# Gated recurrence, normalised residuals, dense and routed expert feed-forward layers

A Trainium2 kernel in raw Bass, and a series of changes to it. Each change is traced through the code, then its result is given.

The kernel walks the tokens in groups of 512, two groups to a sequence, as a software pipeline: in one step each engine works on group `now`, on `nxt` and on `far`. PE does the transposes and the split-precision matmuls into `psT`, `psA`, `psH` and `psY`; ACT rounds most high parts and applies the activations; DVE forms most low parts, statistics, scan and routing slots; gpsimd normalises, adds residuals and scatters rows to `xbuf`. A second phase runs the eight experts over `xbuf`, and gpsimd scatters their results to `out` by the token id kept in column `D` of each row. Buffers indexed by `v` alternate with the parity of the group or expert. All order between engines comes from counting semaphores, with `cnt` and `landed` giving the count for a group.

## The inputs

The reference program's inputs, by name, type and shape:

~~~text
L0_attn_x: float32 [16, 1024, 256]
L0_attn_Wg: float32 [256, 256]
L0_attn_bg: float32 [256]
L0_attn_Wo: float32 [256, 256]
L0_attn_bo: float32 [256]
L0_ffn_router_w: float32 [256, 8]
L0_ffn_router_b: float32 [8]
L0_ffn_w1: float32 [8, 256, 1024]
L0_ffn_b1: float32 [8, 1024]
L0_ffn_w2: float32 [8, 1024, 256]
L0_ffn_b2: float32 [8, 256]
L0_ffn_ow1: float32 [256, 1024]
L0_ffn_ob1: float32 [1024]
L0_ffn_ow2: float32 [1024, 256]
L0_ffn_ob2: float32 [256]
~~~

## The kernel

This version passes the check below. Parts that the changes do not touch are left out, as marked.

~~~python
from contextlib import ExitStack
import concourse.bass as bass
from concourse import mybir
ALU = mybir.AluOpType
ACT = mybir.ActivationFunctionType
F32 = mybir.dt.float32
F32R = mybir.dt.float32r
BF16 = mybir.dt.bfloat16
I32 = mybir.dt.int32
AX_X = mybir.AxisListType.X
P = 128
D = 256
DC = D // P
H = 1024
HC = H // P
E = 8
C = 320
TG = 4
GT = TG * P
ROW = D + 1
PITCH = 260
ET = -(-C // P)
EPS = 1e-5
NOWHERE = 1.0e6
TIE = 2.0 ** -25
def grp(i, u, k):
    return i + (u + k) // 2, (u + k) % 2
def cnt(g, n, k):
    return g[0] * (2 * n) + (g[1] * n + k)
def landed(g, n=1):
    return g[0] * (16 * n) + 16 * n
def live(g, n):
    return not isinstance(g[0], int) or 0 <= 2 * g[0] + g[1] < n
def sandwich_kernel(nc, x, Wg, bg, Wo, bo, router_w, router_b, w1, b1, w2, b2, ow1, ob1, ow2, ob2, out):
    B, L, _ = x.shape
    N = B * L
    NG = N // GT
    assert L == 2 * GT and Wg.shape == (D, D) and w1.shape == (E, D, H)
    out_rows = out.rearrange("b l d -> (b l) d")
    with ExitStack() as ctx:
        def sb(name, shape, dt=F32):
            return ctx.enter_context(nc.sbuf_tensor(name, shape, dt))
        def sem(name):
            return ctx.enter_context(nc.semaphore(name))
        def sems(name):
            return [sem(f"{name}{v}") for v in range(2)]
        xbuf = nc.dram_tensor("xbuf", [E * C, ROW], F32).ap()
# ... lines 48 to 62 left out
        BG = OB1 + HC
        ident = sb("ident", [P, P])
        upto = sb("upto", [P, P], BF16)
        ones = sb("ones", [P, P], BF16)
        first = sb("first", [P, E])
        row0 = sb("row0", [P, E])
        mhalf = sb("mhalf", [P, TG])
        zrow = sb("zrow", [P, ROW])
        id_int = sb("id_int", [P, 2, TG], I32)
        xin = [sb(f"xin{v}", [P, TG, D]) for v in range(2)]
        tok = sb("tok", [P, TG, D])
        xnT = sb("xnT", [P, DC, GT])
        xnT_hi = sb("xnT_hi", [P, DC, GT], F32R)
        xnT_lo = sb("xnT_lo", [P, DC, GT], F32R)
        keep = sb("keep", [P, DC, GT])
        hst = [sb(f"hst{v}", [P, DC, GT]) for v in range(2)]
        hst_hi = sb("hst_hi", [P, DC, GT], F32R)
        hst_lo = sb("hst_lo", [P, DC, GT], F32R)
        att = sb("att", [P, TG, D])
        x1 = [sb(f"x1_{v}", [P, TG, PITCH]) for v in range(2)]
        tok2 = sb("tok2", [P, TG, D])
        xfT_hi = sb("xfT_hi", [P, DC, GT], F32R)
# ... lines 85 to 88 left out
        ysb = sb("ysb", [P, TG, D])
        outt = [sb(f"outt{v}", [P, TG, D]) for v in range(2)]
        st = [sb(f"st{k}", [P, TG, 6]) for k in range(4)]
        mv = [sb(f"mv{k}", [P, TG, 2]) for k in range(4)]
# ... lines 93 to 105 left out
        idx = [sb(f"idx{v}", [P, TG], I32) for v in range(2)]
        oidx = [sb(f"oidx{v}", [P, ET], I32) for v in range(2)]
        psT = ctx.enter_context(nc.psum_tensor("psT", [P, DC, GT], F32))
        psA = ctx.enter_context(nc.psum_tensor("psA", [P, 2, GT], F32))
        psH = ctx.enter_context(nc.psum_tensor("psH", [P, 2, GT], F32))
        psY = ctx.enter_context(nc.psum_tensor("psY", [P, 2, GT], F32))
        psA_t = psA[:].rearrange("p a (t d) -> p (a t) d", d=D)
        psY_t = psY[:].rearrange("p a (t d) -> p (a t) d", d=D)
        logits = psT[:, 0, 0:TG * 2 * E].rearrange("p (t e) -> p t e", t=TG)
        ranks = psT[:, 1, 0:TG * E].rearrange("p (t e) -> p t e", t=TG)
        s_x_in = sems("s_x_in")
        s_xbuf0 = sem("s_xbuf0")
        s_w = {n: sem(f"s_w_{n}") for n in ("wg", "wo", "rw", "ow", "bias", "bcast")}
        s_const = sem("s_const")
        s_held = sem("s_held")
        s_held_v = sem("s_held_v")
        s_pc = sem("s_pc")
        s_id = sem("s_id")
        s_bias_z = sem("s_bias_z")
        s_wT = sem("s_wT")
        s_wT_hi = sem("s_wT_hi")
        s_wT_lo = sem("s_wT_lo")
        s_rw_hi = sem("s_rw_hi")
        s_rw_lo = sem("s_rw_lo")
        s_ow_hi = sem("s_ow_hi")
        s_ow_lo = sem("s_ow_lo")
        s_biasT = sem("s_biasT")
        s_st = [sem(f"s_st{k}") for k in range(4)]
        s_ag = [sem(f"s_ag{k}") for k in range(4)]
        s_ve = [sem(f"s_ve{k}") for k in range(4)]
        s_rs = [sem(f"s_rs{k}") for k in range(4)]
        s_nm = [sem(f"s_nm{k}") for k in range(4)]
        s_tok = sem("s_tok")
        s_T0 = sem("s_T0")
        s_xn_hi = sem("s_xn_hi")
        s_xn_lo = sem("s_xn_lo")
        s_gate = sem("s_gate")
        s_keep = sem("s_keep")
        s_ngx = sem("s_ngx")
        s_scan = sem("s_scan")
        s_h_hi = sem("s_h_hi")
        s_h_lo = sem("s_h_lo")
        s_wo = sem("s_wo")
        s_att = sem("s_att")
        s_u = sem("s_u")
# ... lines 151 to 158 left out
        s_rank = sem("s_rank")
        s_sl = sem("s_sl")
        s_idx = sem("s_idx")
        s_seen = sem("s_seen")
# ... lines 163 to 169 left out
        s_z = sem("s_z")
        s_out = sem("s_out")
        s_st_out = sems("s_st_out")
        s_we = [sems(f"s_we{m}_") for m in (1, 2)]
        s_we_hi = sem("s_we_hi")
# ... lines 175 to 180 left out
        def stage_w1():
            return stage[:, 0, :].rearrange("p (c h) -> p c h", c=DC)
        def stage_w2():
            return stage[:, 1, :].rearrange("p (c d) -> p c d", c=HC)
        @block.sync
        def _(sp):
            def load(g):
                i, v = g
                sp.dma_start(xin[v][:], x[i, v * GT:(v + 1) * GT, :].rearrange("(t p) d -> p t d", p=P))\
                    .then_inc(s_x_in[v], 16)
            load((0, 0))
            wg_raw = outt[0][:, 0:DC, :]
            wo_raw = outt[1][:, 0:DC, :]
            sp.dma_start(wg_raw, Wg.rearrange("(c p) d -> p c d", p=P)).then_inc(s_w["wg"], 16)
            sp.wait_ge(s_bias_z, 1)
            sp.dma_start(bias_rows[0:OB1, :], b1.rearrange("e (j p) -> (e j) p", p=P)).then_inc(s_w["bias"], 16)
            sp.dma_start(bias_rows[OB1:BG, :], ob1.rearrange("(j p) -> j p", p=P)).then_inc(s_w["bias"], 16)
# ... lines 198 to 205 left out
            sp.dma_start(b2_b[:], b2.partition_broadcast(P)).then_inc(s_w["bcast"], 16)
            sp.wait_ge(s_const, 1)
            sp.dma_start(xbuf.rearrange("(n p) c -> p n c", p=P),
                         zrow[:].unsqueeze(1).to_broadcast([P, E * C // P, ROW])).then_inc(s_xbuf0, 16)
            def load_weights(e):
                i, v = e
                ei = i * 2 + v
                sp.dma_start(stage_w1(), w1[ei].rearrange("(c p) h -> p c h", p=P)).then_inc(s_we[0][v], 16)
                sp.dma_start(stage_w2(), w2[ei].rearrange("(c p) d -> p c d", p=P)).then_inc(s_we[1][v], 16)
            def step(i, u):
                now, nxt, far = grp(i, u, 0), grp(i, u, 1), grp(i, u, 3)
                if live(far, NG):
                    sp.wait_ge(s_x1, cnt(nxt, 1, 1))
                    load(far)
                if live(now, NG):
                    sp.wait_ge(s_out, cnt(now, 1, 1))
                    sp.dma_start(out[now[0], now[1] * GT:(now[1] + 1) * GT, :].rearrange("(t p) d -> p t d", p=P),
                                 outt[now[1]][:]).then_inc(s_st_out[now[1]], 16)
            step(-1, 1)
            sp.wait_ge(s_ow_hi, 4)
            sp.wait_ge(s_ow_lo, 4)
            load_weights((0, 0))
            for u in range(2):
                step(0, u)
            with sp.Fori(1, NG // 2 - 2) as i:
                for u in range(2):
                    step(i, u)
            for u in range(4):
                step(*grp(NG // 2 - 2, u, 0))
            def load_rows(e):
                i, v = e
                ei = i * 2 + v
                rows = xbuf.rearrange("(e c) w -> e c w", c=C)[ei]
                full = (C // P) * P
                sp.dma_start(x1[v][:, 0:C // P, 0:ROW], rows[0:full].rearrange("(t p) c -> p t c", p=P))\
                    .then_inc(s_xe[v], 16)
                sp.dma_start(x1[v][0:C - full, C // P, 0:ROW], rows[full:C]).then_inc(s_xe[v], 16)
# ... lines 243 to 247 left out
            sp.wait_ge(s_we_lo, 8)
            load_weights((0, 1))
            def estep(i, u):
                now, nxt, far = grp(i, u, 0), grp(i, u, 1), grp(i, u, 2)
                if live(far, E):
                    sp.wait_ge(s_we_hi, cnt(nxt, 8, 8))
                    sp.wait_ge(s_we_lo, cnt(nxt, 8, 8))
                    load_weights(far)
                    sp.wait_ge(s_out, cnt(now, 1, 1) + NG)
                    load_rows(far)
            for u in range(2):
                estep(0, u)
            with sp.Fori(1, E // 2 - 1) as i:
                for u in range(2):
                    estep(i, u)
        @block.gpsimd
        def _(pool):
            pool.memset(ident[:], 0.0).then_inc(s_pc, 1)
            pool.memset(upto[:], 1.0).then_inc(s_pc, 1)
# ... lines 267 to 276 left out
            pool.iota(row0[:], pattern=[[C, E]], base=-1, channel_multiplier=0, allow_small_or_imprecise_dtypes=True)
            pool.iota(id_int[:], pattern=[[GT, 2], [P, TG]], base=0, channel_multiplier=1).then_inc(s_const, 1)
            pool.wait_ge(s_const, 1)
            for v in range(2):
                pool.tensor_copy(x1[v][:, :, D:ROW], id_int[:, v, :].unsqueeze(2)).then_inc(s_id, 1)
            def deviation(k, g, n, extra=0):
                pool.wait_ge(s_ve[k], cnt(g, 1, 1) + extra)
                pool.tensor_tensor(rstd[k][:, 0:n], veps[k][:, 0:n], mhalf[:, 0:n], ALU.pow).then_inc(s_rs[k], 1)
                pool.wait_ge(s_rs[k], cnt(g, 1, 1) + extra)
                pool.tensor_tensor(nmr[k][:, 0:n], nmean[k][:, 0:n], rstd[k][:, 0:n], ALU.mult).then_inc(s_nm[k], 1)
            def norm0(g):
                i, v = g
                deviation(0, g, TG)
                pool.wait_ge(s_nm[0], cnt(g, 1, 1))
                pool.wait_ge(s_T0, cnt(g, 2, 0))
                pool.sem_inc(s_held, 1)
                for t in range(TG):
                    last = pool.tensor_scalar(tok[:, t, :], xin[v][:, t, :], rstd[0][:, t:t + 1], nmr[0][:, t:t + 1],
                                              ALU.mult, ALU.add)
                last.then_inc(s_tok, 1)
            def dispatch(g):
                i, v = g
                pool.wait_ge(s_idx, cnt(g, 1, 1))
                pool.sem_inc(s_held, 1)
                for t in range(TG):
                    pool.indirect_dma_start(out=xbuf, out_offset=bass.IndirectOffsetOnAxis(idx[v][:, t:t + 1], 0),
                                            in_=x1[v][:, t, 0:ROW], in_offset=None, bounds_check=E * C - 1,
                                            oob_is_err=False).then_inc(s_scat[v], 16)
            def residual1(g):
                i, v = g
                deviation(1, g, TG)
                if live(grp(i, v, -2), NG):
                    pool.wait_ge(s_scat[v], landed(grp(i, v, -2), TG))
                    pool.sem_inc(s_held, 1)
                    pool.tensor_scalar(x1[v][:, :, D:ROW], x1[v][:, :, D:ROW], float(2 * GT), None, ALU.add)\
                        .then_inc(s_id, 1)
                pool.wait_ge(s_u, cnt(g, 1, 1))
                pool.tensor_tensor(x1[v][:, :, 0:D], att[:], xin[v][:], ALU.add).then_inc(s_x1, 1)
            def norm2(g, n, base=0):
                i, v = g
                deviation(2, g, n, base)
                pool.wait_ge(s_nm[2], cnt(g, 1, 1) + base)
                pool.wait_ge(s_T1, cnt(g, 2, 0) + 2 * base)
                pool.sem_inc(s_held, 1)
                for t in range(n):
                    last = pool.tensor_scalar(tok2[:, t, :], x1[v][:, t, 0:D], rstd[2][:, t:t + 1],
                                              nmr[2][:, t:t + 1], ALU.mult, ALU.add)
                last.then_inc(s_tok2, 1)
            def state_lo(g):
                i, v = g
                pool.wait_ge(s_wo, cnt(g, 2, 0))
                for c in range(DC):
                    pool.wait_ge(s_h_hi, cnt(g, 2, c + 1))
                    pool.tensor_tensor(hst_lo[:, c, :], hst[v][:, c, :], hst_hi[:, c, :].bitcast(F32), ALU.subtract)\
                        .then_inc(s_h_lo, 1)
            def step(i, u):
                now, nxt, far = grp(i, u, 0), grp(i, u, 1), grp(i, u, 2)
                if live(now, NG):
                    if isinstance(i, int) and i == 0 and u == 0:
                        pool.wait_ge(s_xbuf0, 16)
                    dispatch(now)
                if live(far, NG):
                    norm0(far)
                if live(nxt, NG):
                    residual1(nxt)
                    norm2(nxt, TG)
                if live(far, NG):
                    state_lo(far)
                if live(now, NG):
                    residual2(now)
            def residual2(g):
                i, v = g
                deviation(3, g, TG)
                pool.wait_ge(s_z, cnt(g, 1, 1))
                if live(grp(i, v, -2), NG):
                    pool.wait_ge(s_st_out[v], landed(grp(i, v, -2)))
                pool.tensor_tensor(outt[v][:], ysb[:], x1[v][:, :, 0:D], ALU.add).then_inc(s_out, 1)
            def weights_hi(e, j):
                i, v = e
                m, q = j // 4, j % 4
                if q == 0:
                    pool.wait_ge(s_we[m][v], landed(e))
                    pool.sem_inc(s_held, 1)
                dst = (W1, W2)[m][v][0][:].rearrange("p a b -> p (a b)")
                pool.tensor_copy(dst[:, q * 512:(q + 1) * 512], stage[:, m, q * 512:(q + 1) * 512])\
                    .then_inc(s_we_hi, 1)
            step(-1, 0)
            step(-1, 1)
            pool.wait_ge(s_xbuf0, 16)
            for j in range(8):
                weights_hi((0, 0), j)
            for u in range(2):
                step(0, u)
            with pool.Fori(1, NG // 2 - 1) as i:
                for u in range(2):
                    step(i, u)
            for u in range(2):
                step(NG // 2 - 1, u)
            def enorm(e):
                i, v = e
                norm2(e, ET, NG)
                if live(grp(i, v, -2), E):
                    pool.wait_ge(s_fin[v], landed(grp(i, v, -2), ET))
                pool.sem_inc(s_held, 1)
                pool.tensor_copy(oidx[v][:].unsqueeze(2), x1[v][:, 0:ET, D:ROW]).then_inc(s_oidx, 1)
            def finish(e):
                i, v = e
                deviation(3, e, ET, NG)
                pool.wait_ge(s_z, cnt(e, 1, 1) + NG)
                pool.tensor_tensor(outt[v][:, 0:ET, :], ysb[:, 0:ET, :], x1[v][:, 0:ET, 0:D], ALU.add)\
                    .then_inc(s_out, 1)
                pool.wait_ge(s_out, cnt(e, 1, 1) + NG)
                pool.wait_ge(s_oidx, cnt(e, 1, 1))
                pool.sem_inc(s_held, 1)
                for t in range(ET):
                    n = min(P, C - t * P)
                    pool.indirect_dma_start(out=out_rows, out_offset=bass.IndirectOffsetOnAxis(oidx[v][0:n, t:t + 1], 0),
                                            in_=outt[v][0:n, t, :], in_offset=None, bounds_check=N - 1,
                                            oob_is_err=False).then_inc(s_fin[v], 16)
            def estep(i, u):
                now, nxt = grp(i, u, 0), grp(i, u, 1)
                if live(nxt, E):
                    enorm(nxt)
                    pool.wait_ge(s_l2, cnt(now, HC, 0) + EL1)
                    for j in range(8):
                        weights_hi(nxt, j)
                finish(now)
            enorm((0, 0))
            for v in range(2):
                pool.wait_ge(s_st_out[v], landed((NG // 2 - 1, 0)))
            for u in range(2):
                estep(0, u)
            with pool.Fori(1, E // 2 - 1) as i:
                for u in range(2):
                    estep(i, u)
            for u in range(2):
                estep(E // 2 - 1, u)
            for v in range(2):
                pool.wait_ge(s_fin[v], landed((E // 2 - 1, 0), ET))
        @block.scalar
        def _(act):
            act.wait_ge(s_w["bias"], 48)
            act.wait_ge(s_wT, 1)
            act.activation(biasT[:], psT[:, 0, 0:P], ACT.Copy).then_inc(s_biasT, 1)
            for n, W in enumerate((WgT, WoT)):
                act.wait_ge(s_wT, n + 2)
                act.activation(W[0][:], psA_t[:, 2 * n:2 * n + 2, :], ACT.Copy).then_inc(s_wT_hi, 1)
            def relu(g, j, n, bias, base=0):
                act.wait_ge(s_l1, cnt(g, HC, j + 1) + base)
                act.wait_ge(s_hid_lo, cnt(g, HC, max(j - 1, 0)) + base)
                act.activation(hid[j % 2][:, 0:n], psH[:, j % 2, 0:n], ACT.Relu, bias=bias).then_inc(s_hid, 1)
                act.wait_ge(s_hid, cnt(g, HC, j + 1) + base)
                act.wait_ge(s_l2, cnt(g, HC, max(j - 3, 0)) + base)
                act.activation(hid_hi[j % 4][:, 0:n], hid[j % 2][:, 0:n], ACT.Copy).then_inc(s_hid_hi, 1)
            def norm1(g):
                act.wait_ge(s_nm[1], cnt(g, 1, 1))
                act.wait_ge(s_att, cnt(g, 2, 2))
                for t in range(TG):
                    last = act.activation(att[:, t, :], att[:, t, :], ACT.Identity, bias=nmr[1][:, t:t + 1],
                                          scale=rstd[1][:, t:t + 1])
                last.then_inc(s_u, 1)
            def norm3(g, n, base=0):
                act.wait_ge(s_nm[3], cnt(g, 1, 1) + base)
                act.wait_ge(s_y, cnt(g, 2, 2) + 2 * base)
                for t in range(n):
                    last = act.activation(ysb[:, t, :], ysb[:, t, :], ACT.Identity, bias=nmr[3][:, t:t + 1],
                                          scale=rstd[3][:, t:t + 1])
                last.then_inc(s_z, 1)
            def xn_hi(g):
                act.wait_ge(s_gate, cnt(g, 2, 0))
                act.wait_ge(s_scan, cnt(g, 2, 0))
                for c in range(DC):
                    act.wait_ge(s_T0, cnt(g, 2, c + 1))
                    act.activation(xnT[:, c, :], psT[:, c, :], ACT.Copy)
                    act.activation(xnT_hi[:, c, :], psT[:, c, :], ACT.Copy).then_inc(s_xn_hi, 1)
            def sigmoid(g):
                act.wait_ge(s_scan, cnt(g, 2, 0))
                for c in range(DC):
                    act.wait_ge(s_gate, cnt(g, 2, c + 1))
                    act.activation(keep[:, c, :], psA[:, c, :], ACT.Sigmoid, bias=neg_bg[:, c:c + 1], scale=-1.0)\
                        .then_inc(s_keep, 1)
            def state_hi(g):
                i, v = g
                act.wait_ge(s_wo, cnt(g, 2, 0))
                for c in range(DC):
                    act.wait_ge(s_scan, cnt(g, 2, c + 1))
                    act.activation(hst_hi[:, c, :], hst[v][:, c, :], ACT.Copy).then_inc(s_h_hi, 1)
            def xf_hi(g, n, base=0):
                act.wait_ge(s_l1, cnt(g, HC, 0) + HC * base)
                act.wait_ge(s_lg, cnt(g, 1, 0) if not base else NG)
                for c in range(DC):
                    act.wait_ge(s_T1, cnt(g, 2, c + 1) + 2 * base)
                    act.activation(xfT_hi[:, c, 0:n], psT[:, c, 0:n], ACT.Copy).then_inc(s_xf_hi, 1)
            def step(i, u):
                now, nxt, far = grp(i, u, 0), grp(i, u, 1), grp(i, u, 2)
                run, up, ahead = live(now, NG), live(nxt, NG), live(far, NG)
                def hidden(js):
                    if run:
                        for j in js:
                            relu(now, j, GT, biasT[:, OB1 + j:OB1 + j + 1])
                hidden(range(0, 4))
                if ahead:
                    xn_hi(far)
                if up:
                    norm1(nxt)
                hidden(range(4, 6))
                if ahead:
                    sigmoid(far)
                hidden(range(6, 7))
                if ahead:
                    state_hi(far)
                hidden(range(7, 8))
                if up:
                    xf_hi(nxt, GT)
                if run:
                    norm3(now, TG)
            act.wait_ge(s_biasT, 2)
            step(-1, 0)
            act.wait_ge(s_w["rw"], 16)
            act.activation(rw[:, :, 0:E], rw_raw[:], ACT.Copy).then_inc(s_rw_hi, 1)
            act.wait_ge(s_w["ow"], 32)
            for m, W in enumerate((W1, W2)):
# ... lines 499 to 508 left out
            for u in range(2):
                step(NG // 2 - 1, u)
            def estep(i, u):
                now, nxt = grp(i, u, 0), grp(i, u, 1)
                for j in range(HC):
                    col = (now[0] * 2 + now[1]) * HC + j
                    relu(now, j, C, biasT[:, bass.ds(col, 1)], EL1)
                if live(nxt, E):
                    xf_hi(nxt, C, NG)
                norm3(now, ET, NG)
            xf_hi((0, 0), C, NG)
            for u in range(2):
                estep(0, u)
            with act.Fori(1, E // 2 - 1) as i:
                for u in range(2):
                    estep(i, u)
# ... lines 525 to 527 left out
        def _(dve):
            dve.memset(bias_rows[:], 0.0).then_inc(s_bias_z, 1)
            dve.memset(seen[:], 0.0).then_inc(s_seen, 1)
            dve.wait_ge(s_biasT, 1)
            dve.tensor_scalar(neg_bg[:], biasT[:, BG:BG + DC], -1.0, None, ALU.mult).then_inc(s_biasT, 1)
            for n, W in enumerate((WgT, WoT)):
                dve.wait_ge(s_wT_hi, n + 1)
                dve.tensor_tensor(W[1][:], psA_t[:, 2 * n:2 * n + 2, :], W[0][:].bitcast(F32), ALU.subtract)\
                    .then_inc(s_wT_lo, 1)
            def stats(k, src, g, n, base=0):
                for t in range(n):
                    last = dve.bn_stats(st[k][:, t, :], src(t))
                last.then_inc(s_st[k], 1)
                dve.wait_ge(s_st[k], cnt(g, 1, 1) + base)
                dve.sem_inc(s_held_v, 1)
                for t in range(n):
                    last = dve.bn_aggr(mv[k][:, t, :], st[k][:, t, :])
                last.then_inc(s_ag[k], 1)
                dve.wait_ge(s_nm[k], cnt(g, 1, 0) + base)
                dve.wait_ge(s_ag[k], cnt(g, 1, 1) + base)
                dve.tensor_scalar(veps[k][:, 0:n].unsqueeze(2), mv[k][:, 0:n, 1:2], EPS, None, ALU.add)
                dve.tensor_scalar(nmean[k][:, 0:n].unsqueeze(2), mv[k][:, 0:n, 0:1], -1.0, None, ALU.mult)\
                    .then_inc(s_ve[k], 1)
            def stats0(g):
                i, v = g
                dve.wait_ge(s_x_in[v], landed(g))
                stats(0, lambda t: xin[v][:, t, :], g, TG)
            def xn_lo(g):
                dve.wait_ge(s_gate, cnt(g, 2, 0))
                for c in range(DC):
                    dve.wait_ge(s_xn_hi, cnt(g, 2, c + 1))
                    dve.tensor_tensor(xnT_lo[:, c, :], xnT[:, c, :], xnT_hi[:, c, :].bitcast(F32), ALU.subtract)\
                        .then_inc(s_xn_lo, 1)
            def recurrence(g):
                i, v = g
                if live(grp(i, v, -2), NG):
                    dve.wait_ge(s_h_lo, cnt(grp(i, v, -2), 2, 2))
                for c in range(DC):
                    dve.wait_ge(s_keep, cnt(g, 2, c + 1))
                    dve.scalar_tensor_tensor(out=xnT[:, c, :], in0=keep[:, c, :], scalar=-1.0, in1=xnT[:, c, :],
                                             op0=ALU.add, op1=ALU.mult).then_inc(s_ngx, 1)
                    if v == 1:
                        dve.wait_ge(s_scan, cnt(g, 2, 0))
                    dve.wait_ge(s_ngx, cnt(g, 2, c + 1))
                    carry = hst[0][:, c, GT - 1:GT] if v == 1 else 0.0
                    dve.tensor_tensor_scan(hst[v][:, c, :], keep[:, c, :], xnT[:, c, :], carry, ALU.mult,
                                           ALU.subtract).then_inc(s_scan, 1)
            def attended(g):
                if live(grp(g[0], g[1], -1), NG):
                    dve.wait_ge(s_x1, cnt(g, 1, 0))
                for a in range(2):
                    dve.wait_ge(s_wo, cnt(g, 2, a + 1))
                    dve.tensor_tensor(att[:, 2 * a:2 * a + 2, :], psA_t[:, 2 * a:2 * a + 2, :],
                                      bo_b[:].unsqueeze(1).to_broadcast([P, 2, D]), ALU.add).then_inc(s_att, 1)
            def stats1(g):
                dve.wait_ge(s_att, cnt(g, 2, 2))
                stats(1, lambda t: att[:, t, :], g, TG)
            def stats2(g):
                dve.wait_ge(s_x1, cnt(g, 1, 1))
                stats(2, lambda t: x1[g[1]][:, t, 0:D], g, TG)
            def xf_lo(g, n, base=0):
                for c in range(DC):
                    dve.wait_ge(s_xf_hi, cnt(g, 2, c + 1) + 2 * base)
                    dve.tensor_tensor(xfT_lo[:, c, 0:n], psT[:, c, 0:n], xfT_hi[:, c, 0:n].bitcast(F32),
                                      ALU.subtract).then_inc(s_xf_lo, 1)
            def choose(g):
                def link(n):
                    dve.wait_ge(s_rt, cnt(g, 6, n))
# ... lines 596 to 602 left out
                link(3)
                dve.tensor_tensor(lg[2][:], lg[1][:], lmax[:].unsqueeze(2).to_broadcast([P, TG, E]), ALU.subtract)\
                    .then_inc(s_rt, 1)
                link(4)
# ... lines 607 to 610 left out
                dve.tensor_reduce(cmax[:], cand[:], AX_X, ALU.max).then_inc(s_rt, 1)
                link(6)
                if live(grp(g[0], g[1], -1), NG):
                    dve.wait_ge(s_rank, cnt(g, 1, 0))
                dve.tensor_tensor(oh[:], cand[:], cmax[:].unsqueeze(2).to_broadcast([P, TG, E]), ALU.is_equal)\
                    .then_inc(s_oh, 1)
            def place(g):
                i, v = g
                def link(n):
                    dve.wait_ge(s_sl, cnt(g, 4, n))
                dve.wait_ge(s_rank, cnt(g, 1, 1))
                dve.tensor_tensor(rk[0][:], ranks, row0[:].unsqueeze(1).to_broadcast([P, TG, E]), ALU.add)
                dve.tensor_scalar(rk[1][:], ranks, C + 0.5, NOWHERE, ALU.is_ge, ALU.mult)
                dve.tensor_reduce(seen_g[:], oh[:].rearrange("p t e -> p e t"), AX_X, ALU.add).then_inc(s_sl, 1)
                link(1)
                dve.tensor_tensor(rk[2][:], rk[0][:], rk[1][:], ALU.add).then_inc(s_sl, 1)
                dve.tensor_tensor(seen[:], seen[:], seen_g[:], ALU.add).then_inc(s_seen, 1)
                link(2)
                dve.tensor_tensor(rk[3][:], rk[2][:], oh[:], ALU.mult).then_inc(s_sl, 1)
                link(3)
                dve.tensor_reduce(slot[:], rk[3][:], AX_X, ALU.add).then_inc(s_sl, 1)
                link(4)
                if live(grp(i, v, -2), NG):
                    dve.wait_ge(s_scat[v], landed(grp(i, v, -2), TG))
                dve.tensor_copy(idx[v][:], slot[:]).then_inc(s_idx, 1)
            def lo(g, j, n, base=0):
                dve.wait_ge(s_hid_hi, cnt(g, HC, j + 1) + base)
                dve.tensor_tensor(hid_lo[j % 4][:, 0:n], hid[j % 2][:, 0:n], hid_hi[j % 4][:, 0:n].bitcast(F32),
                                  ALU.subtract).then_inc(s_hid_lo, 1)
            def result(g, bias, n, base=0):
                dve.wait_ge(s_l2, cnt(g, HC, HC) + HC * base)
                if base or live(grp(g[0], g[1], -1), NG):
                    dve.wait_ge(s_out, cnt(g, 1, 0) + base)
                for a in range(2):
                    k = min(n - 2 * a, 2)
                    dve.tensor_tensor(ysb[:, 2 * a:2 * a + k, :], psY_t[:, 2 * a:2 * a + k, :],
                                      bias.to_broadcast([P, k, D]), ALU.add).then_inc(s_y, 1)
            def stats3(g, n, base=0):
                dve.wait_ge(s_y, cnt(g, 2, 2) + 2 * base)
                stats(3, lambda t: ysb[:, t, :], g, n, base)
            def step(i, u):
                now, nxt, far = grp(i, u, 0), grp(i, u, 1), grp(i, u, 2)
                run, up, ahead = live(now, NG), live(nxt, NG), live(far, NG)
                def low(*js):
                    if run:
                        for j in js:
                            lo(now, j, GT)
                low(0)
                if ahead:
                    stats0(far)
                if run:
                    place(now)
                low(1)
                if up:
                    attended(nxt)
                low(2)
                if up:
                    stats1(nxt)
                low(3)
                if ahead:
                    xn_lo(far)
                low(4)
                if up:
                    stats2(nxt)
                low(5)
                if ahead:
                    recurrence(far)
                low(6, 7)
                if up:
                    xf_lo(nxt, GT)
                if run:
                    result(now, ob2_b[:].unsqueeze(1), TG)
                if up:
                    choose(nxt)
                if run:
                    stats3(now, TG)
            step(-1, 0)
            dve.wait_ge(s_rw_hi, 1)
            dve.tensor_tensor(rw[:, :, E:2 * E], rw_raw[:], rw[:, :, 0:E].bitcast(F32), ALU.subtract).then_inc(s_rw_lo, 1)
            for m, W in enumerate((W1, W2)):
                for q in range(2):
# ... lines 692 to 698 left out
            def weights_lo(e, j):
                i, v = e
                m, q = j // 4, j % 4
                hi = (W1, W2)[m][v][0][:].rearrange("p a b -> p (a b)")[:, q * 512:(q + 1) * 512]
                dst = (W1, W2)[m][v][1][:].rearrange("p a b -> p (a b)")[:, q * 512:(q + 1) * 512]
                dve.wait_ge(s_we_hi, cnt(e, 8, j + 1))
                dve.tensor_tensor(dst, stage[:, m, q * 512:(q + 1) * 512], hi.bitcast(F32), ALU.subtract)\
                    .then_inc(s_we_lo, 1)
# ... lines 707 to 715 left out
            def estats(e):
                i, v = e
                dve.wait_ge(s_xe[v], landed(e, 2))
                stats(2, lambda t: x1[v][:, t, 0:D], e, ET, NG)
            def estep(i, u):
                now, nxt = grp(i, u, 0), grp(i, u, 1)
                lo(now, 0, C, EL1)
                lo(now, 1, C, EL1)
                if live(nxt, E):
                    estats(nxt)
                for j in range(2, HC):
                    lo(now, j, C, EL1)
                    if live(nxt, E):
                        weights_lo(nxt, j - 2)
                if live(nxt, E):
                    xf_lo(nxt, C, NG)
                ei = now[0] * 2 + now[1]
                result(now, b2_b[:, bass.ds(ei, 1), :], ET, NG)
                if live(nxt, E):
                    weights_lo(nxt, 6)
                    weights_lo(nxt, 7)
                stats3(now, ET, NG)
# ... lines 738 to 747 left out
        def _(pe):
            def blocks(dst, src, t, c, inc=None):
                mm = pe.transpose(dst, src, ident[:])
                return mm
            pe.wait_ge(s_const, 1)
            pe.wait_ge(s_w["bias"], 48)
            pe.transpose(psT[:, 0, 0:P], bias_rows[:], ident[:]).then_inc(s_wT, 1)
            for n, (name, raw) in enumerate((("wg", outt[0]), ("wo", outt[1]))):
                pe.wait_ge(s_w[name], 16)
# ... lines 757 to 761 left out
            def split_product(dst, w, ws, r, rs, k, last_k):
                w_hi, w_lo = w[0][ws], w[1][ws]
                r_hi, r_lo = r[0][rs], r[1][rs]
                pe.matmul(dst, w_hi, r_hi, start=(k == 0), stop=False)
                pe.matmul(dst, w_hi, r_lo, start=False, stop=False)
                return pe.matmul(dst, w_lo, r_hi, start=False, stop=(k == last_k))
            ALL = slice(None)
            def transposes0(g):
                pe.wait_ge(s_tok, cnt(g, 1, 1))
                prev = grp(g[0], g[1], -2)
                if live(prev, NG):
                    pe.wait_ge(s_idx, cnt(prev, 1, 1))
                for c in range(DC):
                    for t in range(TG):
                        last = pe.transpose(psT[:, c, t * P:(t + 1) * P], tok[:, t, c * P:(c + 1) * P], ident[:])
                    last.then_inc(s_T0, 1)
            def gate(g):
                pe.wait_ge(s_xn_hi, cnt(g, 2, 2))
                pe.wait_ge(s_xn_lo, cnt(g, 2, 2))
                prev = grp(g[0], g[1], -1)
                if live(prev, NG):
                    pe.wait_ge(s_att, cnt(prev, 2, 2))
                for m in range(DC):
                    for k in range(DC):
                        last = split_product(psA[:, m, :], WgT, (ALL, k, slice(m * P, (m + 1) * P)),
                                             (xnT_hi, xnT_lo), (ALL, k, ALL), k, DC - 1)
                    last.then_inc(s_gate, 1)
            def project(g):
                pe.wait_ge(s_keep, cnt(g, 2, 2))
                pe.wait_ge(s_h_hi, cnt(g, 2, 2))
                pe.wait_ge(s_h_lo, cnt(g, 2, 2))
                for t in range(TG):
                    for k in range(DC):
                        last = split_product(psA_t[:, t, :], (hst_hi, hst_lo), (ALL, k, slice(t * P, (t + 1) * P)),
                                             WoT, (ALL, k, ALL), k, DC - 1)
                    if t % 2:
                        last.then_inc(s_wo, 1)
            def transposes1(g, n, base=0):
                pe.wait_ge(s_tok2, cnt(g, 1, 1) + base)
                if base == 0:
                    far = grp(g[0], g[1], 1)
                    if live(far, NG):
                        pe.wait_ge(s_xn_hi, cnt(far, 2, 2))
                    elif live(g, NG):
                        pe.wait_ge(s_idx, cnt(g, 1, 0))
# ... lines 807 to 810 left out
                for c in range(DC):
                    for t in range(n):
                        last = pe.transpose(psT[:, c, t * P:(t + 1) * P], tok2[:, t, c * P:(c + 1) * P], ident[:])
                    last.then_inc(s_T1, 1)
            def route(g):
                pe.wait_ge(s_xf_hi, cnt(g, 2, 2))
                pe.wait_ge(s_xf_lo, cnt(g, 2, 2))
                for t in range(TG):
                    for k in range(DC):
                        pe.matmul(logits[:, t, :], xfT_hi[:, k, t * P:(t + 1) * P], rw[:, k, :], start=(k == 0),
                                  stop=False)
                        last = pe.matmul(logits[:, t, 0:E], xfT_lo[:, k, t * P:(t + 1) * P], rw[:, k, 0:E],
                                         start=False, stop=(k == DC - 1))
                last.then_inc(s_lg, 1)
            def rank(g):
                pe.wait_ge(s_seen, cnt(g, 1, 1))
                pe.wait_ge(s_oh, cnt(g, 1, 1))
                pe.matmul(ranks, upto[:], oh[:], start=True, stop=False)
                pe.matmul(ranks, ones[:], seen[:].unsqueeze(1).to_broadcast([P, TG, E]), start=False, stop=False)
                for k in range(1, TG):
                    last = pe.matmul(ranks[:, k:TG, :], ones[:], oh[:, 0:TG - k, :], start=False, stop=(k == TG - 1))
                last.then_inc(s_rank, 1)
            def layer1(g, j, n, w, base=0):
                pe.wait_ge(s_hid, cnt(g, HC, max(j - 1, 0)) + base)
                for k in range(DC):
                    last = split_product(psH[:, j % 2, 0:n], w, (ALL, k, slice(j * P, (j + 1) * P)),
                                         (xfT_hi, xfT_lo), (ALL, k, slice(0, n)), k, DC - 1)
                last.then_inc(s_l1, 1)
            def layer2(g, j, n, w, base=0):
# ... lines 840 to 848 left out
                last.then_inc(s_l2, 1)
            def step(i, u):
                now, nxt, far = grp(i, u, 0), grp(i, u, 1), grp(i, u, 2)
                run, up, ahead = live(now, NG), live(nxt, NG), live(far, NG)
                if run:
                    layer1(now, 0, GT, W1[1])
                    layer1(now, 1, GT, W1[1])
                    rank(now)
                if up:
                    project(nxt)
                for j in range(2, HC):
                    if run:
                        layer1(now, j, GT, W1[1])
                        if j == 2 and live(grp(i, u, -1), NG):
                            pe.wait_ge(s_y, cnt(now, 2, 0))
                        layer2(now, j - 2, TG, W2[1])
                    if j == 3 and ahead:
                        transposes0(far)
                    if j == 5 and ahead:
                        gate(far)
                if up:
                    transposes1(nxt, TG)
                if run:
                    layer2(now, HC - 2, TG, W2[1])
                    layer2(now, HC - 1, TG, W2[1])
                if up:
                    route(nxt)
# ... lines 876 to 887 left out
            def estep(i, u):
                now, nxt = grp(i, u, 0), grp(i, u, 1)
                pe.wait_ge(s_we_lo, cnt(now, 8, 8))
                pe.wait_ge(s_xf_hi, cnt(now, 2, 2) + 2 * NG)
                pe.wait_ge(s_xf_lo, cnt(now, 2, 2) + 2 * NG)
                for j in range(HC + 2):
                    if j < HC:
                        layer1(now, j, C, W1[u], EL1)
                    if j == HC and live(nxt, E):
                        transposes1(nxt, ET, NG)
                    if j >= 2:
                        if j == 2:
                            pe.wait_ge(s_y, cnt(now, 2, 0) + 2 * NG)
                        layer2(now, j - 2, ET, W2[u], EL1)
# ... lines 902 to 909 left out
_INS = ["L0_attn_x", "L0_attn_Wg", "L0_attn_bg", "L0_attn_Wo", "L0_attn_bo", "L0_ffn_router_w", "L0_ffn_router_b",
        "L0_ffn_w1", "L0_ffn_b1", "L0_ffn_w2", "L0_ffn_b2", "L0_ffn_ow1", "L0_ffn_ob1", "L0_ffn_ow2", "L0_ffn_ob2"]
def kernel(**inputs):
# ... lines 913 to 917 left out
    for name in _INS:
        a = np.ascontiguousarray(inputs[name])
        arrays[name] = a
        args.append(nc.dram_tensor(name, a.shape, mybir.dt.from_np(a.dtype), kind="ExternalInput").ap())
    args.append(nc.dram_tensor("out", arrays["L0_attn_x"].shape, F32, kind="ExternalOutput").ap())
# ... lines 923 to 926 left out
~~~

## The check

Each version is built for the chip and then run in the instruction-level simulator with its race detector on. The run must end, and the outputs must be finite and agree with the reference within bounds. A version can fail by a data race (a PSUM bank conflict among them), a semaphore race, a deadlock, NaN or inf, wrong values, a read of memory that it has not written, or a refusal by the build. The simulator fills memory that was never written with NaN and refuses most reads of bytes that still belong to an earlier tile.

## Change 1, to the kernel above

~~~diff
--- before.py
+++ after.py
@@ -117,8 +117,6 @@
         s_xbuf0 = sem("s_xbuf0")
         s_w = {n: sem(f"s_w_{n}") for n in ("wg", "wo", "rw", "ow", "bias", "bcast")}
         s_const = sem("s_const")
-        s_held = sem("s_held")
-        s_held_v = sem("s_held_v")
         s_pc = sem("s_pc")
         s_id = sem("s_id")
         s_bias_z = sem("s_bias_z")
@@ -138,6 +136,7 @@
         s_tok = sem("s_tok")
         s_T0 = sem("s_T0")
         s_xn_hi = sem("s_xn_hi")
+        s_xn = sem("s_xn")
         s_xn_lo = sem("s_xn_lo")
         s_gate = sem("s_gate")
         s_keep = sem("s_keep")
@@ -254,6 +253,7 @@
                     sp.wait_ge(s_we_lo, cnt(nxt, 8, 8))
                     load_weights(far)
                     sp.wait_ge(s_out, cnt(now, 1, 1) + NG)
+                    sp.wait_ge(s_oidx, cnt(now, 1, 1))
                     load_rows(far)
             for u in range(2):
                 estep(0, u)
@@ -289,7 +289,7 @@
                 deviation(0, g, TG)
                 pool.wait_ge(s_nm[0], cnt(g, 1, 1))
                 pool.wait_ge(s_T0, cnt(g, 2, 0))
-                pool.sem_inc(s_held, 1)
+                pool.wait_ge(s_const, 1)
                 for t in range(TG):
                     last = pool.tensor_scalar(tok[:, t, :], xin[v][:, t, :], rstd[0][:, t:t + 1], nmr[0][:, t:t + 1],
                                               ALU.mult, ALU.add)
@@ -297,7 +297,7 @@
             def dispatch(g):
                 i, v = g
                 pool.wait_ge(s_idx, cnt(g, 1, 1))
-                pool.sem_inc(s_held, 1)
+                pool.wait_ge(s_const, 1)
                 for t in range(TG):
                     pool.indirect_dma_start(out=xbuf, out_offset=bass.IndirectOffsetOnAxis(idx[v][:, t:t + 1], 0),
                                             in_=x1[v][:, t, 0:ROW], in_offset=None, bounds_check=E * C - 1,
@@ -307,7 +307,7 @@
                 deviation(1, g, TG)
                 if live(grp(i, v, -2), NG):
                     pool.wait_ge(s_scat[v], landed(grp(i, v, -2), TG))
-                    pool.sem_inc(s_held, 1)
+                    pool.wait_ge(s_const, 1)
                     pool.tensor_scalar(x1[v][:, :, D:ROW], x1[v][:, :, D:ROW], float(2 * GT), None, ALU.add)\
                         .then_inc(s_id, 1)
                 pool.wait_ge(s_u, cnt(g, 1, 1))
@@ -317,7 +317,7 @@
                 deviation(2, g, n, base)
                 pool.wait_ge(s_nm[2], cnt(g, 1, 1) + base)
                 pool.wait_ge(s_T1, cnt(g, 2, 0) + 2 * base)
-                pool.sem_inc(s_held, 1)
+                pool.wait_ge(s_const, 1)
                 for t in range(n):
                     last = pool.tensor_scalar(tok2[:, t, :], x1[v][:, t, 0:D], rstd[2][:, t:t + 1],
                                               nmr[2][:, t:t + 1], ALU.mult, ALU.add)
@@ -356,7 +356,7 @@
                 m, q = j // 4, j % 4
                 if q == 0:
                     pool.wait_ge(s_we[m][v], landed(e))
-                    pool.sem_inc(s_held, 1)
+                    pool.wait_ge(s_const, 1)
                 dst = (W1, W2)[m][v][0][:].rearrange("p a b -> p (a b)")
                 pool.tensor_copy(dst[:, q * 512:(q + 1) * 512], stage[:, m, q * 512:(q + 1) * 512])\
                     .then_inc(s_we_hi, 1)
@@ -377,7 +377,7 @@
                 norm2(e, ET, NG)
                 if live(grp(i, v, -2), E):
                     pool.wait_ge(s_fin[v], landed(grp(i, v, -2), ET))
-                pool.sem_inc(s_held, 1)
+                pool.wait_ge(s_const, 1)
                 pool.tensor_copy(oidx[v][:].unsqueeze(2), x1[v][:, 0:ET, D:ROW]).then_inc(s_oidx, 1)
             def finish(e):
                 i, v = e
@@ -387,7 +387,7 @@
                     .then_inc(s_out, 1)
                 pool.wait_ge(s_out, cnt(e, 1, 1) + NG)
                 pool.wait_ge(s_oidx, cnt(e, 1, 1))
-                pool.sem_inc(s_held, 1)
+                pool.wait_ge(s_const, 1)
                 for t in range(ET):
                     n = min(P, C - t * P)
                     pool.indirect_dma_start(out=out_rows, out_offset=bass.IndirectOffsetOnAxis(oidx[v][0:n, t:t + 1], 0),
@@ -444,11 +444,11 @@
                 last.then_inc(s_z, 1)
             def xn_hi(g):
                 act.wait_ge(s_gate, cnt(g, 2, 0))
+                for c in range(DC):
+                    act.wait_ge(s_T0, cnt(g, 2, c + 1))
+                    act.activation(xnT_hi[:, c, :], psT[:, c, :], ACT.Copy).then_inc(s_xn_hi, 1)
                 act.wait_ge(s_scan, cnt(g, 2, 0))
-                for c in range(DC):
-                    act.wait_ge(s_T0, cnt(g, 2, c + 1))
-                    act.activation(xnT[:, c, :], psT[:, c, :], ACT.Copy)
-                    act.activation(xnT_hi[:, c, :], psT[:, c, :], ACT.Copy).then_inc(s_xn_hi, 1)
+                act.activation(xnT[:], psT[:], ACT.Copy).then_inc(s_xn, 1)
             def sigmoid(g):
                 act.wait_ge(s_scan, cnt(g, 2, 0))
                 for c in range(DC):
@@ -539,7 +539,7 @@
                     last = dve.bn_stats(st[k][:, t, :], src(t))
                 last.then_inc(s_st[k], 1)
                 dve.wait_ge(s_st[k], cnt(g, 1, 1) + base)
-                dve.sem_inc(s_held_v, 1)
+                dve.wait_ge(s_bias_z, 1)
                 for t in range(n):
                     last = dve.bn_aggr(mv[k][:, t, :], st[k][:, t, :])
                 last.then_inc(s_ag[k], 1)
@@ -556,7 +556,7 @@
                 dve.wait_ge(s_gate, cnt(g, 2, 0))
                 for c in range(DC):
                     dve.wait_ge(s_xn_hi, cnt(g, 2, c + 1))
-                    dve.tensor_tensor(xnT_lo[:, c, :], xnT[:, c, :], xnT_hi[:, c, :].bitcast(F32), ALU.subtract)\
+                    dve.tensor_tensor(xnT_lo[:, c, :], psT[:, c, :], xnT_hi[:, c, :].bitcast(F32), ALU.subtract)\
                         .then_inc(s_xn_lo, 1)
             def recurrence(g):
                 i, v = g
@@ -788,8 +788,9 @@
                     last.then_inc(s_gate, 1)
             def project(g):
                 pe.wait_ge(s_keep, cnt(g, 2, 2))
-                pe.wait_ge(s_h_hi, cnt(g, 2, 2))
-                pe.wait_ge(s_h_lo, cnt(g, 2, 2))
+                for k in range(DC):
+                    pe.wait_ge(s_h_hi, cnt(g, 2, k + 1))
+                    pe.wait_ge(s_h_lo, cnt(g, 2, k + 1))
                 for t in range(TG):
                     for k in range(DC):
                         last = split_product(psA_t[:, t, :], (hst_hi, hst_lo), (ALL, k, slice(t * P, (t + 1) * P)),
~~~

The change removes s_held and s_held_v in favour of waits on s_const and s_bias_z, adds an s_oidx wait, splits project's waits, copies xnT later, and makes xn_lo read psT. Two things are to be checked: whether psT stays unwritten until the xnT copy and xn_lo have both read it, and whether recurrence reads xnT only after the copy that increments s_xn has finished.

`psT[:, c, :]` holds 512 fp32 values per partition, so each chunk is one 2 KiB bank. PE's `transposes0(far)` fills both banks and `transposes1(nxt)` overwrites them later in the step. By then `gate(far)` has waited for both `s_xn_lo` increments, and `s_tok2` follows from `norm1(nxt)`, which ACT queues behind the `xnT` copy. The PE writes are held back.

`recurrence` waits on `s_keep`, not on `s_xn`. `sigmoid(far)` raises `s_keep` and stands behind the copy in ACT's strict FIFO, so `xnT` is ready.

The two readers are left. For group (0, 0), ACT's first `xnT_hi` copy raises `s_xn_hi` to 1, which releases DVE's subtraction on bank 0. ACT copies bank 1, passes `act.wait_ge(s_scan, cnt(g, 2, 0))` at 0, and starts `act.activation(xnT[:], psT[:], ACT.Copy)`, which reads bank 0 again. `xn_hi` waits on `s_gate`, `s_T0` and `s_scan`, none of which counts that subtraction. The Trainium skill's page "PSUM — Partial Sum Buffer" states that two engines on one bank and quadrant collide, reads included.

Verdict: it fails with a data race.

Result: the version failed with a data race.

~~~text
PsumBankConflict: PSUM bank conflict (core 0): Activation READ(psT) and the earlier DVE READ(psT) both use PSUM bank 0, partitions 0-31, and nothing orders them: the earlier instruction is DVE instruction #16 and engine Activation is only synchronized with DVE instructions through #15. Two engines may not access one 2048-byte PSUM bank within the same 32-partition quadrant at the same time, reads included and whether or not their bytes overlap (here partitions 0-127 on DVE and 0-127 on Activation): the bank is one single-ported RAM per partition and the hardware does not arbitrate. On trn2 the NEFF runs to completion and NRT reports TRAINIUM_NC_ERROR_TYPE_PSUM_COLLISION (NRT_EXEC_COMPLETED_WITH_ERR, code 1004), a colliding read can return corrupted data and a colliding Activation or DVE write is mostly dropped; measured for every pairing of a PE write, an Activation read or write and a DVE read or write in one block, clean across quadrants and across banks. Order the two with a semaphore wait, or put them on different banks. (neuron-cc's scheduler fences such pairs, in a pass concourse does not run; Tile serializes the accesses to each PSUM bank.)
[cut]
~~~

## Change 2, to the kernel above

~~~diff
--- before.py
+++ after.py
@@ -70,6 +70,8 @@
         zrow = sb("zrow", [P, ROW])
         id_int = sb("id_int", [P, 2, TG], I32)
         xin = [sb(f"xin{v}", [P, TG, D]) for v in range(2)]
+        xe = [xin[v][:].rearrange("p t d -> p (t d)")[:, 0:ET * PITCH].rearrange("p (t d) -> p t d", d=PITCH)
+              for v in range(2)]
         tok = sb("tok", [P, TG, D])
         xnT = sb("xnT", [P, DC, GT])
         xnT_hi = sb("xnT_hi", [P, DC, GT], F32R)
@@ -212,15 +214,18 @@
                 ei = i * 2 + v
                 sp.dma_start(stage_w1(), w1[ei].rearrange("(c p) h -> p c h", p=P)).then_inc(s_we[0][v], 16)
                 sp.dma_start(stage_w2(), w2[ei].rearrange("(c p) d -> p c d", p=P)).then_inc(s_we[1][v], 16)
+            def store(g):
+                i, v = g
+                sp.wait_ge(s_out, cnt(g, 1, 1))
+                sp.dma_start(out[i, v * GT:(v + 1) * GT, :].rearrange("(t p) d -> p t d", p=P), outt[v][:])\
+                    .then_inc(s_st_out[v], 16)
             def step(i, u):
-                now, nxt, far = grp(i, u, 0), grp(i, u, 1), grp(i, u, 3)
+                prev, nxt, far = grp(i, u, -1), grp(i, u, 1), grp(i, u, 3)
+                if live(prev, NG):
+                    store(prev)
                 if live(far, NG):
                     sp.wait_ge(s_x1, cnt(nxt, 1, 1))
                     load(far)
-                if live(now, NG):
-                    sp.wait_ge(s_out, cnt(now, 1, 1))
-                    sp.dma_start(out[now[0], now[1] * GT:(now[1] + 1) * GT, :].rearrange("(t p) d -> p t d", p=P),
-                                 outt[now[1]][:]).then_inc(s_st_out[now[1]], 16)
             step(-1, 1)
             sp.wait_ge(s_ow_hi, 4)
             sp.wait_ge(s_ow_lo, 4)
~~~

The change defines views xe of xin and makes the sync engine's step store the previous group, before its load, where it stored the current group after it. Two things are to be checked: whether s_out for the previous group can be reached without the load(far) now queued behind store, and whether every group's store is issued, so that s_st_out reaches the counts gpsimd waits for.

For group q, `store` sits in sync step q+1 and waits for `s_out` at q+1, raised by `residual2` in gpsimd's step q. That step reaches no group beyond q+2, loaded in sync step q-1. The load behind the store is for group q+4, so no circle forms.

The last step has `prev` = (NG//2-1, 0). `store` is a new name, so unchanged lines cannot call it for (NG//2-1, 1). `s_st_out[1]` ends at 16*(NG//2-1), while gpsimd waits for 16*(NG//2) ahead of its expert steps: that wait is never met.

An earlier point breaks first. The last `s_out` count awaited in sync's steps falls from NG to NG-1, so sync can leave them before the last `residual2` has read `x1[1]`. `estep` starts loading at expert 2, so expert 1's `load_rows` precedes it; its body has no wait and writes `x1[1]`. That `residual2` waits on `s_ve[3]`, `s_rs[3]`, `s_z` and `s_st_out[1]`, none of which covers `s_xe[1]`. The read and the DMA write race.

Verdict: it fails with a data race.

Result: the version failed with a data race.

~~~text
RaceCondition: Single-core race (core 0)
READ(x1_1) without proper synchronization with prior op WRITE(x1_1) that updates s_xe1 to 16, but this READ only waited on s_xe1 >= 0. The prior op is SDMA packets on HWDGE queue of SP (qSPDynamicHW) engines 0,1,2,3,4,5,6,7,8,9,10,11,12,13,14,15 (#80 on engine 0).
Prior Instruction I-150 :  SP DMACopy out=[dt.float32@x1_1_set:[[1040, 128], [260, 2], [1, 257]]] in=[dt.float32@xbuf_set+82240:[[257, 128], [32896, 2], [1, 257]]] queue=qSPDynamicHW mode=Copy oob_is_err=True cce_op=AluOpType.bypass single_packet=False ant_dge_precooked=True  update:S[s_xe1]+=16
[cut]
~~~

## Change 3, to the kernel above

~~~diff
--- before.py
+++ after.py
@@ -617,7 +617,7 @@
             def place(g):
                 i, v = g
                 def link(n):
-                    dve.wait_ge(s_sl, cnt(g, 4, n))
+                    dve.wait_ge(s_sl, cnt(g, 5, n))
                 dve.wait_ge(s_rank, cnt(g, 1, 1))
                 dve.tensor_tensor(rk[0][:], ranks, row0[:].unsqueeze(1).to_broadcast([P, TG, E]), ALU.add)
                 dve.tensor_scalar(rk[1][:], ranks, C + 0.5, NOWHERE, ALU.is_ge, ALU.mult)
@@ -788,8 +788,9 @@
                     last.then_inc(s_gate, 1)
             def project(g):
                 pe.wait_ge(s_keep, cnt(g, 2, 2))
-                pe.wait_ge(s_h_hi, cnt(g, 2, 2))
-                pe.wait_ge(s_h_lo, cnt(g, 2, 2))
+                for k in range(DC):
+                    pe.wait_ge(s_h_hi, cnt(g, 2, k + 1))
+                    pe.wait_ge(s_h_lo, cnt(g, 2, k + 1))
                 for t in range(TG):
                     for k in range(DC):
                         last = split_product(psA_t[:, t, :], (hst_hi, hst_lo), (ALL, k, slice(t * P, (t + 1) * P)),
~~~

The change makes link in place count five s_sl increments per group where it counted four, and makes project wait on s_h_hi and s_h_lo chunk by chunk. Two things are to be checked: whether place increments s_sl as many times per group as link assumes, and whether project's waits cover both chunks of hst_hi and hst_lo before its first matmul.

`place` raises `s_sl` four times per group: on the reduction into `seen_g`, on `rk[2]`, on `rk[3]` and on `slot`. For group (0, 0), `cnt(g, 5, n)` asks for 1, 2, 3 and 4, and each is reached in turn. For group (0, 1), `link(1)` asks for 5 + 1 = 6. The count stands at 4, and the `seen_g` reduction makes it 5. The sixth increment would come from `rk[2]`, which stands behind this wait in DVE's own queue.

In `project` the loop waits for 2q+1 and then 2q+2 on both `s_h_hi` and `s_h_lo` of group q. It finishes before the first `split_product`, so both chunks are covered.

The circle closes from DVE outwards. DVE has run `low(0)` of group (0, 1), so `s_hid_lo` is 8 + 1 = 9, and `low(1)` lies behind `place`. ACT's `relu` at j = 3 waits for 10 and stops. gpsimd's `dispatch` waits for `s_idx` at 2 and sees 1, since `place` cannot reach its last copy. The four increments of `s_sl` all sit on DVE, which waits for itself: deadlock.

Verdict: it deadlocks.

Result: the version deadlocked.

~~~text
DeadlockException: Deadlock detected!
simulate(): machine quiescent with 36 timeline(s) still parked — deadlock:
  core 0 I-1120: parked on SemWait { wait: SyncWait { sync_type: semaphore, id: 173, ant_name: Some("s_hid_lo"), wait_mode: sem_ge_imm, wait_value: Some(10), wait_reg: None }, receive_overhead_ns: 8 }
  core 0 I-1122: parked on DeviceAcquire { device: Engine { engine: Activation, component: WAIT_STAGE }, role: OTHER, parts: DeviceParts { mask: 65535, mode: 0 } }
  core 0 I-2365: parked on SemWait { wait: SyncWait { sync_type: semaphore, id: 165, ant_name: Some("s_sl"), wait_mode: sem_ge_imm, wait_value: Some(6), wait_reg: None }, receive_overhead_ns: 7 }
  core 0 I-2366: parked on DeviceAcquire { device: Engine { engine: DVE, component: WAIT_STAGE }, role: OTHER, parts: DeviceParts { mask: 65535, mode: 0 } }
[cut]
~~~

## Change 4, to the kernel above

~~~diff
--- before.py
+++ after.py
@@ -289,7 +289,6 @@
                 deviation(0, g, TG)
                 pool.wait_ge(s_nm[0], cnt(g, 1, 1))
                 pool.wait_ge(s_T0, cnt(g, 2, 0))
-                pool.sem_inc(s_held, 1)
                 for t in range(TG):
                     last = pool.tensor_scalar(tok[:, t, :], xin[v][:, t, :], rstd[0][:, t:t + 1], nmr[0][:, t:t + 1],
                                               ALU.mult, ALU.add)
@@ -297,7 +296,6 @@
             def dispatch(g):
                 i, v = g
                 pool.wait_ge(s_idx, cnt(g, 1, 1))
-                pool.sem_inc(s_held, 1)
                 for t in range(TG):
                     pool.indirect_dma_start(out=xbuf, out_offset=bass.IndirectOffsetOnAxis(idx[v][:, t:t + 1], 0),
                                             in_=x1[v][:, t, 0:ROW], in_offset=None, bounds_check=E * C - 1,
@@ -307,7 +305,6 @@
                 deviation(1, g, TG)
                 if live(grp(i, v, -2), NG):
                     pool.wait_ge(s_scat[v], landed(grp(i, v, -2), TG))
-                    pool.sem_inc(s_held, 1)
                     pool.tensor_scalar(x1[v][:, :, D:ROW], x1[v][:, :, D:ROW], float(2 * GT), None, ALU.add)\
                         .then_inc(s_id, 1)
                 pool.wait_ge(s_u, cnt(g, 1, 1))
@@ -317,7 +314,6 @@
                 deviation(2, g, n, base)
                 pool.wait_ge(s_nm[2], cnt(g, 1, 1) + base)
                 pool.wait_ge(s_T1, cnt(g, 2, 0) + 2 * base)
-                pool.sem_inc(s_held, 1)
                 for t in range(n):
                     last = pool.tensor_scalar(tok2[:, t, :], x1[v][:, t, 0:D], rstd[2][:, t:t + 1],
                                               nmr[2][:, t:t + 1], ALU.mult, ALU.add)
@@ -788,8 +784,9 @@
                     last.then_inc(s_gate, 1)
             def project(g):
                 pe.wait_ge(s_keep, cnt(g, 2, 2))
-                pe.wait_ge(s_h_hi, cnt(g, 2, 2))
-                pe.wait_ge(s_h_lo, cnt(g, 2, 2))
+                for k in range(DC):
+                    pe.wait_ge(s_h_hi, cnt(g, 2, k + 1))
+                    pe.wait_ge(s_h_lo, cnt(g, 2, k + 1))
                 for t in range(TG):
                     for k in range(DC):
                         last = split_product(psA_t[:, t, :], (hst_hi, hst_lo), (ALL, k, slice(t * P, (t + 1) * P)),
~~~

The change drops the s_held increments from norm0, dispatch, residual1 and norm2, and makes project wait on s_h_hi and s_h_lo chunk by chunk. Two things are to be checked: whether the remaining waits in those four functions order every read of rstd, nmr, idx and x1 after its producer, and whether project's waits cover both chunks of hst_hi and hst_lo before its first matmul.

`deviation` raises `s_rs[k]` on the power into `rstd`, waits for that count, and raises `s_nm[k]` on the product into `nmr`. `norm0` and `norm2` wait for `s_nm` at the group's count, so both tensors are complete. `dispatch` waits for `s_idx`, raised by DVE's copy into `idx[v]`. DVE passed the `s_x1` wait of `stats2(g)` one step before `place(g)`, so `s_idx` also covers `x1[v]`, and for a group `s_nm[2]` rests on the same `stats2`; for an expert it rests on `estats`, which waits for `s_xe[v]`.

In `residual1` the id addition waits for `s_scat[v]`, 64 counts per earlier group of that parity, which is four DMAs of 16. It stands ahead of the addition that raises `s_x1`. The Trainium skill's page "GPSIMD Engine Reference" states that each core keeps its 16 partitions and starts an instruction after its share of the one before, so `s_x1` covers the ids too. The deleted lines only raise `s_held`.

`state_hi` and `state_lo` raise their semaphores once per chunk. For group q, the loop in `project` ends with both at 2q+2, and the matmuls are issued after that loop, so both chunks are present.

Verdict: it passes the check.

Result: the version passed the check.

## Change 5, on top of change 4

~~~diff
--- before.py
+++ after.py
@@ -289,6 +289,7 @@
                 deviation(0, g, TG)
                 pool.wait_ge(s_nm[0], cnt(g, 1, 1))
                 pool.wait_ge(s_T0, cnt(g, 2, 0))
+                pool.sem_inc(s_held, 1)
                 for t in range(TG):
                     last = pool.tensor_scalar(tok[:, t, :], xin[v][:, t, :], rstd[0][:, t:t + 1], nmr[0][:, t:t + 1],
                                               ALU.mult, ALU.add)
@@ -296,6 +297,7 @@
             def dispatch(g):
                 i, v = g
                 pool.wait_ge(s_idx, cnt(g, 1, 1))
+                pool.sem_inc(s_held, 1)
                 for t in range(TG):
                     pool.indirect_dma_start(out=xbuf, out_offset=bass.IndirectOffsetOnAxis(idx[v][:, t:t + 1], 0),
                                             in_=x1[v][:, t, 0:ROW], in_offset=None, bounds_check=E * C - 1,
@@ -305,6 +307,7 @@
                 deviation(1, g, TG)
                 if live(grp(i, v, -2), NG):
                     pool.wait_ge(s_scat[v], landed(grp(i, v, -2), TG))
+                    pool.sem_inc(s_held, 1)
                     pool.tensor_scalar(x1[v][:, :, D:ROW], x1[v][:, :, D:ROW], float(2 * GT), None, ALU.add)\
                         .then_inc(s_id, 1)
                 pool.wait_ge(s_u, cnt(g, 1, 1))
@@ -314,6 +317,7 @@
                 deviation(2, g, n, base)
                 pool.wait_ge(s_nm[2], cnt(g, 1, 1) + base)
                 pool.wait_ge(s_T1, cnt(g, 2, 0) + 2 * base)
+                pool.sem_inc(s_held, 1)
                 for t in range(n):
                     last = pool.tensor_scalar(tok2[:, t, :], x1[v][:, t, 0:D], rstd[2][:, t:t + 1],
                                               nmr[2][:, t:t + 1], ALU.mult, ALU.add)
@@ -352,7 +356,6 @@
                 m, q = j // 4, j % 4
                 if q == 0:
                     pool.wait_ge(s_we[m][v], landed(e))
-                    pool.sem_inc(s_held, 1)
                 dst = (W1, W2)[m][v][0][:].rearrange("p a b -> p (a b)")
                 pool.tensor_copy(dst[:, q * 512:(q + 1) * 512], stage[:, m, q * 512:(q + 1) * 512])\
                     .then_inc(s_we_hi, 1)
@@ -361,9 +364,7 @@
             pool.wait_ge(s_xbuf0, 16)
             for j in range(8):
                 weights_hi((0, 0), j)
-            for u in range(2):
-                step(0, u)
-            with pool.Fori(1, NG // 2 - 1) as i:
+            with pool.Fori(0, NG // 2 - 1) as i:
                 for u in range(2):
                     step(i, u)
             for u in range(2):
@@ -373,7 +374,6 @@
                 norm2(e, ET, NG)
                 if live(grp(i, v, -2), E):
                     pool.wait_ge(s_fin[v], landed(grp(i, v, -2), ET))
-                pool.sem_inc(s_held, 1)
                 pool.tensor_copy(oidx[v][:].unsqueeze(2), x1[v][:, 0:ET, D:ROW]).then_inc(s_oidx, 1)
             def finish(e):
                 i, v = e
@@ -383,7 +383,6 @@
                     .then_inc(s_out, 1)
                 pool.wait_ge(s_out, cnt(e, 1, 1) + NG)
                 pool.wait_ge(s_oidx, cnt(e, 1, 1))
-                pool.sem_inc(s_held, 1)
                 for t in range(ET):
                     n = min(P, C - t * P)
                     pool.indirect_dma_start(out=out_rows, out_offset=bass.IndirectOffsetOnAxis(oidx[v][0:n, t:t + 1], 0),
~~~

The change restores the s_held increments in norm0, dispatch, residual1 and norm2, drops them from weights_hi, enorm and finish, and folds gpsimd's unrolled first steps into a Fori starting at 0. Two things are to be checked: whether the remaining waits in finish order its indirect DMAs after oidx and outt are written, and whether residual1 advances the ids in x1 only for groups with a live predecessor two back.

In `finish`, the addition into `outt[v]` raises `s_out`, and gpsimd then waits for `cnt(e, 1, 1) + NG`, which is that increment. The next wait, on `s_oidx` at the expert's count, covers `enorm`'s copy into `oidx[v]`. Both stand ahead of the indirect DMAs, so these are ordered without `s_held`.

`live` returns true whenever `g[0]` is not an `int`. In the version it starts from, `step(0, 0)` had integer indices: `nxt` was (0, 1), two back was (-1, 1), index -1, and `residual1` emitted no id addition. With `i` from `pool.Fori(0, NG // 2 - 1)`, the same test is true when the body is built. On trip 0 the wait asks `s_scat[1]` for -64 + 64 = 0 and passes, and `float(2 * GT)`, 1024, is added to the ids in `x1[1]`.

`id_int` gave group 1 the ids 512 to 1023; they become 1536 to 2047. Each later odd group adds 1024 again, so all stay 1024 too high. `dispatch` carries them into `xbuf`, `enorm` into `oidx`, and `finish` scatters by them. Routed rows of a sequence's second half land in the next sequence, and the last ones exceed `bounds_check=N - 1`. The output is wrong.

Verdict: it gives wrong values.

Result: the version gave wrong values.

~~~text
output 0 (16, 1024, 256): relative error 3.943e-01 (under 2e-2 is asked for); farthest at (3, 873, 93): -6.6475725173950195 for 4.198493003845215
~~~

## Change 6, on top of change 4

~~~diff
--- before.py
+++ after.py
@@ -254,6 +254,7 @@
                     sp.wait_ge(s_we_lo, cnt(nxt, 8, 8))
                     load_weights(far)
                     sp.wait_ge(s_out, cnt(now, 1, 1) + NG)
+                    sp.wait_ge(s_oidx, cnt(now, 1, 1))
                     load_rows(far)
             for u in range(2):
                 estep(0, u)
@@ -289,6 +290,7 @@
                 deviation(0, g, TG)
                 pool.wait_ge(s_nm[0], cnt(g, 1, 1))
                 pool.wait_ge(s_T0, cnt(g, 2, 0))
+                pool.wait_ge(s_const, 1)
                 for t in range(TG):
                     last = pool.tensor_scalar(tok[:, t, :], xin[v][:, t, :], rstd[0][:, t:t + 1], nmr[0][:, t:t + 1],
                                               ALU.mult, ALU.add)
@@ -296,6 +298,7 @@
             def dispatch(g):
                 i, v = g
                 pool.wait_ge(s_idx, cnt(g, 1, 1))
+                pool.wait_ge(s_const, 1)
                 for t in range(TG):
                     pool.indirect_dma_start(out=xbuf, out_offset=bass.IndirectOffsetOnAxis(idx[v][:, t:t + 1], 0),
                                             in_=x1[v][:, t, 0:ROW], in_offset=None, bounds_check=E * C - 1,
@@ -305,6 +308,7 @@
                 deviation(1, g, TG)
                 if live(grp(i, v, -2), NG):
                     pool.wait_ge(s_scat[v], landed(grp(i, v, -2), TG))
+                    pool.sem_inc(s_held, 1)
                     pool.tensor_scalar(x1[v][:, :, D:ROW], x1[v][:, :, D:ROW], float(2 * GT), None, ALU.add)\
                         .then_inc(s_id, 1)
                 pool.wait_ge(s_u, cnt(g, 1, 1))
@@ -314,6 +318,7 @@
                 deviation(2, g, n, base)
                 pool.wait_ge(s_nm[2], cnt(g, 1, 1) + base)
                 pool.wait_ge(s_T1, cnt(g, 2, 0) + 2 * base)
+                pool.sem_inc(s_held, 1)
                 for t in range(n):
                     last = pool.tensor_scalar(tok2[:, t, :], x1[v][:, t, 0:D], rstd[2][:, t:t + 1],
                                               nmr[2][:, t:t + 1], ALU.mult, ALU.add)
~~~

The change adds s_const waits in norm0 and dispatch, restores the s_held increments in residual1 and norm2, and makes the sync engine wait on s_oidx before load_rows. Two things are to be checked: whether s_oidx reaches the awaited count without needing the rows that load_rows then loads, and whether the waits in norm0 and dispatch order their reads of rstd, nmr and idx after the writes.

For expert q, sync's new wait asks `s_oidx` for q+1. `enorm` raises it once per expert, and gpsimd runs `enorm(q)` ahead of its `estep` for q. `enorm(q)` reads the rows of expert q in `x1[v]`; `load_rows(far)` brings expert q+2 into the same buffer and supplies nothing to it. The `s_out` wait just before asks for q+1+NG, raised in `finish(q)`, which also follows `enorm(q)` in gpsimd's queue. The largest q in sync's loop is 5, so it asks for 6 of the 8 increments. The wait is met without the load behind it, and the ids are read before `x1[v]` is overwritten.

gpsimd has already passed `pool.wait_ge(s_const, 1)` in its set-up, so the new waits are met at once. In `norm0`, `s_nm[0]` at the group's count follows the product into `nmr`, and that product waited on `s_rs[0]` for `rstd`. In `dispatch`, `s_idx` at the group's count follows DVE's copy into `idx[v]`. These waits stay ahead of the reads, and `s_const` only adds a satisfied one. In `residual1` and `norm2`, the restored lines raise `s_held` after the waits on `s_scat[v]` and `s_T1`.

Verdict: it passes the check.

Result: the version passed the check.
